# GpSimd gather schedule: pacing waits for the indirect loads and the first round of each pass peeled out of its loop

A Trainium2 kernel in raw Bass, reviewed for correctness before it was run.

## The reference

~~~python
import numpy as np
import jax
import jax.numpy as jnp
def _softmax(x, axis=-1):
    return jax.nn.softmax(x, axis=axis)
def _gelu(x):
    return jax.nn.gelu(x, approximate=True)
def _silu(x):
    return jax.nn.silu(x)
def _sigmoid(x):
    return jax.nn.sigmoid(x)
def _layernorm(x, axis=-1, eps=1e-05):
    m = jnp.mean(x, axis=axis, keepdims=True)
    v = jnp.var(x, axis=axis, keepdims=True)
    return (x - m) / jnp.sqrt(v + eps)
def _scatter_add(tgt, idx, src, axis=0):
    return tgt.at[idx].add(src)
def _segment_sum(src, seg, n):
    return jax.ops.segment_sum(src, seg, n)
kernel_name = 'mk_gnn_resnorm_d2_gnn_r32_e14e48'
def setup_inputs(seed: int=0):
    np.random.seed(seed)
    _w = jnp.asarray
    def _rec_inputs():
        import jax
        import jax.numpy as jnp
        _gk = jax.random.key(seed)
        x = -0.0005121 + 1.001 * jax.random.normal(jax.random.fold_in(_gk, 1), (3125, 64), jnp.float32)
        src = jax.random.randint(jax.random.fold_in(_gk, 2), (100000,), 0, 3125, jnp.int32)
        dst = jnp.minimum((3125 * jax.random.uniform(jax.random.fold_in(_gk, 3), (100000,)) ** 2.0).astype(jnp.int32), 99999)
        _o = jnp.argsort(dst, stable=True)
        src = src[_o]
        dst = dst[_o]
        edge_attr_3 = 0.000669165 + 0.999965 * jax.random.normal(jax.random.fold_in(_gk, 11), (100000, 3), jnp.float32)
        edge_weight1 = jax.random.uniform(jax.random.fold_in(_gk, 13), (100000, 1), jnp.float32, 0.0, 9.99999)
        return (x, src, dst, edge_attr_3, edge_weight1)
    x, src, dst, edge_attr_3, edge_weight1 = _rec_inputs()
    def _L0_gnn_setup():
        import jax, jax.numpy as jnp
        import numpy as np
        N, E, L, HEADS, HID = (50000, 18750, 4, 8, 128)
        IN_C, OUT_C = (64, 64)
        D_HEAD = HID // HEADS
        def _layer_norm(x, g, b, eps=1e-05):
            m = jnp.mean(x, axis=-1, keepdims=True)
            v = jnp.mean((x - m) ** 2, axis=-1, keepdims=True)
            return (x - m) * jax.lax.rsqrt(v + eps) * g + b
        def _transformer_conv(h, src, dst, Wq, bq, Wk, bk, Wv, bv, Ws, bs, Wbeta):
            n, f = h.shape
            q = (h @ Wq.T + bq)[dst].reshape(-1, HEADS, D_HEAD)
            k = (h @ Wk.T + bk)[src].reshape(-1, HEADS, D_HEAD)
            v = (h @ Wv.T + bv)[src].reshape(-1, HEADS, D_HEAD)
            alpha = jnp.sum(q * k, axis=-1) / float(np.sqrt(D_HEAD))
            amax = jax.ops.segment_max(alpha, dst, num_segments=n)
            ex = jnp.exp(alpha - amax[dst])
            denom = jax.ops.segment_sum(ex, dst, num_segments=n)
            a = ex / (denom[dst] + 1e-16)
            out = jax.ops.segment_sum((a[:, :, None] * v).reshape(-1, f), dst, num_segments=n)
            x_r = h @ Ws.T + bs
            beta = jax.nn.sigmoid(jnp.concatenate([out, x_r, out - x_r], axis=-1) @ Wbeta.T)
            return beta * x_r + (1.0 - beta) * out
        def _forward(x, src, dst, Wi, bi, Wq, bq, Wk, bk, Wv, bv, Ws, bs, Wbeta, ln_g, ln_b, W1, b1, W2, b2, Wo, bo):
            h = jax.nn.gelu(x @ Wi.T + bi, approximate=False)
            for i in range(L):
                res = h
                h = _transformer_conv(h, src, dst, Wq[i], bq[i], Wk[i], bk[i], Wv[i], bv[i], Ws[i], bs[i], Wbeta[i])
                h = _layer_norm(h + res, ln_g[i], ln_b[i])
                res = h
                f = jax.nn.gelu(h @ W1[i].T + b1[i], approximate=False) @ W2[i].T + b2[i]
                h = f + res
            return h @ Wo.T + bo
        key = jax.random.key(seed)
        ks = jax.random.split(key, 24)
        rn = lambda k, shp, s=0.05: jax.random.normal(k, shp, jnp.float32) * s
        x = jax.random.normal(ks[0], (N, IN_C), jnp.float32)
        edge_index = jax.random.randint(ks[1], (2, E), 0, N, dtype=jnp.int64)
        return {'x': x, 'edge_index': edge_index, 'Wi': rn(ks[2], (HID, IN_C)), 'bi': jnp.zeros((HID,), jnp.float32), 'Wq': rn(ks[3], (L, HID, HID)), 'bq': jnp.zeros((L, HID), jnp.float32), 'Wk': rn(ks[4], (L, HID, HID)), 'bk': jnp.zeros((L, HID), jnp.float32), 'Wv': rn(ks[5], (L, HID, HID)), 'bv': jnp.zeros((L, HID), jnp.float32), 'Ws': rn(ks[6], (L, HID, HID)), 'bs': jnp.zeros((L, HID), jnp.float32), 'Wbeta': rn(ks[7], (L, 1, 3 * HID)), 'ln_g': jnp.ones((L, HID), jnp.float32), 'ln_b': jnp.zeros((L, HID), jnp.float32), 'W1': rn(ks[8], (L, 4 * HID, HID)), 'b1': jnp.zeros((L, 4 * HID), jnp.float32), 'W2': rn(ks[9], (L, HID, 4 * HID)), 'b2': jnp.zeros((L, HID), jnp.float32), 'Wo': rn(ks[10], (OUT_C, HID)), 'bo': jnp.zeros((OUT_C,), jnp.float32)}
    _L0_gnn_all = _L0_gnn_setup()
    _L0_gnn_in = {k: v for k, v in _L0_gnn_all.items() if k in ('Wi', 'bi', 'Wq', 'bq', 'Wk', 'bk', 'Wv', 'bv', 'Ws', 'bs', 'Wbeta', 'ln_g', 'ln_b', 'W1', 'b1', 'W2', 'b2', 'Wo', 'bo')}
    del _L0_gnn_all
    def _L1_gnn_setup():
        import jax, jax.numpy as jnp
        import numpy as np
        N, E, DIN, DOUT, NB = (50000, 25000, 64, 64, 16)
        MAX_RADIUS = 10.0
        key = jax.random.key(seed)
        ks = jax.random.split(key, 16)
        x = jax.random.normal(ks[0], (N, DIN), dtype=jnp.float32)
        edge_index = jax.random.randint(ks[1], (2, E), 0, N, dtype=jnp.int64)
        edge_vec = jax.random.normal(ks[2], (E, 3), dtype=jnp.float32)
        edge_len = jax.random.uniform(ks[3], (E, 1), dtype=jnp.float32) * MAX_RADIUS
        def lin(k, fan_in, fan_out):
            b = 1.0 / np.sqrt(fan_in)
            kw, kb = jax.random.split(k)
            W = jax.random.uniform(kw, (fan_in, fan_out), minval=-b, maxval=b, dtype=jnp.float32)
            bias = jax.random.uniform(kb, (fan_out,), minval=-b, maxval=b, dtype=jnp.float32)
            return (W, bias)
        mw1, mb1 = lin(ks[4], 2 * DIN + NB, 2 * DOUT)
        mw2, mb2 = lin(ks[5], 2 * DOUT, DOUT)
        uw1, ub1 = lin(ks[6], DIN + DOUT, DOUT)
        uw2, ub2 = lin(ks[7], DOUT, DOUT)
        ln_g = jnp.ones((DOUT,), dtype=jnp.float32)
        ln_b = jnp.zeros((DOUT,), dtype=jnp.float32)
        return {'x': x, 'edge_index': edge_index, 'edge_vec': edge_vec, 'edge_len': edge_len, 'mw1': mw1, 'mb1': mb1, 'mw2': mw2, 'mb2': mb2, 'uw1': uw1, 'ub1': ub1, 'uw2': uw2, 'ub2': ub2, 'ln_g': ln_g, 'ln_b': ln_b}
    _L1_gnn_all = _L1_gnn_setup()
    _L1_gnn_in = {k: v for k, v in _L1_gnn_all.items() if k in ('mw1', 'mb1', 'mw2', 'mb2', 'uw1', 'ub1', 'uw2', 'ub2', 'ln_g', 'ln_b')}
    del _L1_gnn_all
    return {'x': x, 'src': src, 'dst': dst, 'edge_attr_3': edge_attr_3, 'edge_weight1': edge_weight1, 'L0_gnn_Wi': _L0_gnn_in['Wi'], 'L0_gnn_bi': _L0_gnn_in['bi'], 'L0_gnn_Wq': _L0_gnn_in['Wq'], 'L0_gnn_bq': _L0_gnn_in['bq'], 'L0_gnn_Wk': _L0_gnn_in['Wk'], 'L0_gnn_bk': _L0_gnn_in['bk'], 'L0_gnn_Wv': _L0_gnn_in['Wv'], 'L0_gnn_bv': _L0_gnn_in['bv'], 'L0_gnn_Ws': _L0_gnn_in['Ws'], 'L0_gnn_bs': _L0_gnn_in['bs'], 'L0_gnn_Wbeta': _L0_gnn_in['Wbeta'], 'L0_gnn_ln_g': _L0_gnn_in['ln_g'], 'L0_gnn_ln_b': _L0_gnn_in['ln_b'], 'L0_gnn_W1': _L0_gnn_in['W1'], 'L0_gnn_b1': _L0_gnn_in['b1'], 'L0_gnn_W2': _L0_gnn_in['W2'], 'L0_gnn_b2': _L0_gnn_in['b2'], 'L0_gnn_Wo': _L0_gnn_in['Wo'], 'L0_gnn_bo': _L0_gnn_in['bo'], 'L1_gnn_mw1': _L1_gnn_in['mw1'], 'L1_gnn_mb1': _L1_gnn_in['mb1'], 'L1_gnn_mw2': _L1_gnn_in['mw2'], 'L1_gnn_mb2': _L1_gnn_in['mb2'], 'L1_gnn_uw1': _L1_gnn_in['uw1'], 'L1_gnn_ub1': _L1_gnn_in['ub1'], 'L1_gnn_uw2': _L1_gnn_in['uw2'], 'L1_gnn_ub2': _L1_gnn_in['ub2'], 'L1_gnn_ln_g': _L1_gnn_in['ln_g'], 'L1_gnn_ln_b': _L1_gnn_in['ln_b']}
def reference(x, src, dst, edge_attr_3, edge_weight1, L0_gnn_Wi, L0_gnn_bi, L0_gnn_Wq, L0_gnn_bq, L0_gnn_Wk, L0_gnn_bk, L0_gnn_Wv, L0_gnn_bv, L0_gnn_Ws, L0_gnn_bs, L0_gnn_Wbeta, L0_gnn_ln_g, L0_gnn_ln_b, L0_gnn_W1, L0_gnn_b1, L0_gnn_W2, L0_gnn_b2, L0_gnn_Wo, L0_gnn_bo, L1_gnn_mw1, L1_gnn_mb1, L1_gnn_mw2, L1_gnn_mb2, L1_gnn_uw1, L1_gnn_ub1, L1_gnn_uw2, L1_gnn_ub2, L1_gnn_ln_g, L1_gnn_ln_b):
    import jax
    import jax.numpy as jnp
    def _L0_gnn_ref(x, edge_index, Wi, bi, Wq, bq, Wk, bk, Wv, bv, Ws, bs, Wbeta, ln_g, ln_b, W1, b1, W2, b2, Wo, bo):
        import jax, jax.numpy as jnp
        import numpy as np
        N, E, L, HEADS, HID = (50000, 18750, 4, 8, 128)
        IN_C, OUT_C = (64, 64)
        D_HEAD = HID // HEADS
        def _layer_norm(x, g, b, eps=1e-05):
            m = jnp.mean(x, axis=-1, keepdims=True)
            v = jnp.mean((x - m) ** 2, axis=-1, keepdims=True)
            return (x - m) * jax.lax.rsqrt(v + eps) * g + b
        def _transformer_conv(h, src, dst, Wq, bq, Wk, bk, Wv, bv, Ws, bs, Wbeta):
            n, f = h.shape
            q = (h @ Wq.T + bq)[dst].reshape(-1, HEADS, D_HEAD)
            k = (h @ Wk.T + bk)[src].reshape(-1, HEADS, D_HEAD)
            v = (h @ Wv.T + bv)[src].reshape(-1, HEADS, D_HEAD)
            alpha = jnp.sum(q * k, axis=-1) / float(np.sqrt(D_HEAD))
            amax = jax.ops.segment_max(alpha, dst, num_segments=n)
            ex = jnp.exp(alpha - amax[dst])
            denom = jax.ops.segment_sum(ex, dst, num_segments=n)
            a = ex / (denom[dst] + 1e-16)
            out = jax.ops.segment_sum((a[:, :, None] * v).reshape(-1, f), dst, num_segments=n)
            x_r = h @ Ws.T + bs
            beta = jax.nn.sigmoid(jnp.concatenate([out, x_r, out - x_r], axis=-1) @ Wbeta.T)
            return beta * x_r + (1.0 - beta) * out
        def _forward(x, src, dst, Wi, bi, Wq, bq, Wk, bk, Wv, bv, Ws, bs, Wbeta, ln_g, ln_b, W1, b1, W2, b2, Wo, bo):
            h = jax.nn.gelu(x @ Wi.T + bi, approximate=False)
            for i in range(L):
                res = h
                h = _transformer_conv(h, src, dst, Wq[i], bq[i], Wk[i], bk[i], Wv[i], bv[i], Ws[i], bs[i], Wbeta[i])
                h = _layer_norm(h + res, ln_g[i], ln_b[i])
                res = h
                f = jax.nn.gelu(h @ W1[i].T + b1[i], approximate=False) @ W2[i].T + b2[i]
                h = f + res
            return h @ Wo.T + bo
        src, dst = (edge_index[0], edge_index[1])
        return _forward(x, src, dst, Wi, bi, Wq, bq, Wk, bk, Wv, bv, Ws, bs, Wbeta, ln_g, ln_b, W1, b1, W2, b2, Wo, bo)
    def _L1_gnn_ref(x, edge_index, edge_vec, edge_len, mw1, mb1, mw2, mb2, uw1, ub1, uw2, ub2, ln_g, ln_b):
        import jax, jax.numpy as jnp
        import numpy as np
        N, E, DIN, DOUT, NB = (50000, 25000, 64, 64, 16)
        MAX_RADIUS = 10.0
        src, dst = (edge_index[0], edge_index[1])
        dist = edge_len[:, 0]
        centers = jnp.linspace(0.0, MAX_RADIUS, NB)
        width = (centers[1] - centers[0]) * 0.5
        rbf = jnp.exp(-(dist[:, None] - centers) ** 2 / (2.0 * width ** 2))
        msg_in = jnp.concatenate([x[src], x[dst], rbf], axis=-1)
        msg = jax.nn.silu(msg_in @ mw1 + mb1) @ mw2 + mb2
        agg = jax.ops.segment_sum(msg, dst, num_segments=x.shape[0])
        cnt = jax.ops.segment_sum(jnp.ones((dst.shape[0],), dtype=x.dtype), dst, num_segments=x.shape[0])
        agg = agg / jnp.maximum(cnt, 1.0)[:, None]
        upd_in = jnp.concatenate([x, agg], axis=-1)
        out = jax.nn.silu(upd_in @ uw1 + ub1) @ uw2 + ub2
        mu = out.mean(-1, keepdims=True)
        var = ((out - mu) ** 2).mean(-1, keepdims=True)
        out = (out - mu) * jax.lax.rsqrt(var + 1e-05) * ln_g + ln_b
        return out
    edge_index = jnp.stack([src, dst])
    x = _layernorm(x + _L0_gnn_ref(x, edge_index, L0_gnn_Wi, L0_gnn_bi, L0_gnn_Wq, L0_gnn_bq, L0_gnn_Wk, L0_gnn_bk, L0_gnn_Wv, L0_gnn_bv, L0_gnn_Ws, L0_gnn_bs, L0_gnn_Wbeta, L0_gnn_ln_g, L0_gnn_ln_b, L0_gnn_W1, L0_gnn_b1, L0_gnn_W2, L0_gnn_b2, L0_gnn_Wo, L0_gnn_bo), axis=-1)
    x = _layernorm(x + _L1_gnn_ref(x, edge_index, edge_attr_3, edge_weight1, L1_gnn_mw1, L1_gnn_mb1, L1_gnn_mw2, L1_gnn_mb2, L1_gnn_uw1, L1_gnn_ub1, L1_gnn_uw2, L1_gnn_ub2, L1_gnn_ln_g, L1_gnn_ln_b), axis=-1)
    return x
_drawn_inputs = setup_inputs
def setup_inputs(seed=0):
    import zlib
    import numpy as np
    out = dict(_drawn_inputs(seed))
    spreads = {'L0_gnn_bi': (0.0, 0.1),
     'L0_gnn_bq': (0.0, 0.8),
     'L0_gnn_bk': (0.0, 0.8),
     'L0_gnn_bv': (0.0, 0.1),
     'L0_gnn_bs': (0.0, 0.1),
     'L0_gnn_ln_g': (1.0, 0.2),
     'L0_gnn_ln_b': (0.0, 0.1),
     'L0_gnn_b1': (0.0, 0.1),
     'L0_gnn_b2': (0.0, 0.1),
     'L0_gnn_bo': (0.0, 0.1),
     'L1_gnn_ln_g': (1.0, 0.2),
     'L1_gnn_ln_b': (0.0, 0.1)}
    factors = {'edge_weight1': 8.0, 'L0_gnn_Wq': 2.845, 'L0_gnn_Wk': 2.912, 'L1_gnn_mb1': 5.833}
    for name, (base, spread) in spreads.items():
        noise = np.random.default_rng([zlib.crc32(name.encode()), seed]).standard_normal(out[name].shape)
        drawn = base * np.exp(spread * noise) if base else spread * noise
        out[name] = jnp.asarray(drawn.astype(out[name].dtype))
    for name, factor in factors.items():
        out[name] = (out[name] * factor).astype(out[name].dtype)
    return out
~~~

## The kernel before

This version passed the check below.

Parts that the change does not touch are left out, as marked.

~~~python
from contextlib import ExitStack
import numpy as np
import concourse.bass as bass
from concourse import mybir
F32 = mybir.dt.float32
BF16 = mybir.dt.bfloat16
I32 = mybir.dt.int32
ALU = mybir.AluOpType
ACT = mybir.ActivationFunctionType
X = mybir.AxisListType.X
P = 128
N = 3125
E = 100000
L = 4
HEADS, DH = 8, 16
HID = HEADS * DH
NB = -(-N // P)
NPAD = NB * P
TILES = -(-E // P) + 2
PLACES = -(-E // P) + NB - 1
CH = 16
RING = 4
CHUNKS = -(-PLACES // CH)
V = CHUNKS * CH
VC = -(-V // P)
FULL, REM = CHUNKS // RING, CHUNKS % RING
G = 4
NG = CH // G
VW = DH + 1
KVW = HID + HEADS * VW
BW = 5
NI = NB // BW
NT = -(-NB // 4)
GW = BW * P
GA = BW * HEADS * VW
HALF = GW // 2
BIG = 1.0e30
RW = P + 4
SPAN = TILES
HEAD = 512
NEAR = RING
ROUNDS = 4
LAST_PLACES = PLACES - (CHUNKS - 1) * CH
LAST_NG = -(-LAST_PLACES // G)
START = (RING - 1) * NG + 1
NBASIS = 16
STACK = P // NBASIS
HIDDEN = (4, 4, 6, 4, 6)
QS, BAND = 2 * HID, KVW
# ... lines 50 to 52 left out
XW = 65
FIN_W = P + 64 + XW + 1
ASKED = ((0, 0), (1, 0), (2, 0), (3, 0), (0, 1), (1, 1), (4, 0), (2, 1), (3, 1), (4, 1))
PARTS = ((0, 3), (3, 6), (6, 9), (9, 12), (12, 14), (14, 16))
WITHIN = [m for m, (_, end) in enumerate(PARTS) if end % G]
LAST_PARTS = [m for m, (first, _) in enumerate(PARTS) if first < LAST_PLACES]
LAST_HALVES = -(-LAST_PLACES // (CH // 2))
# ... lines 60 to 62 left out
def build_program(nc, a, out):
    with ExitStack() as ctx:
        def sb(name, shape, dt=F32):
            return ctx.enter_context(nc.sbuf_tensor(name, shape, dt))
        def sem(name):
            return ctx.enter_context(nc.semaphore(name))
        def sems(name, n):
            return [sem(f"{name}{k}") for k in range(n)]
        bank = [ctx.enter_context(nc.psum_tensor(f"bank{k}", [P, 512], F32)) for k in range(8)]
        kv_table = nc.dram_tensor("kv_table", [NPAD, KVW], F32, kind="Internal").ap()
        src_table = nc.dram_tensor("src_table", [NPAD, HID], F32, kind="Internal").ap()
        flat_dst = nc.dram_tensor("flat_dst", [VC * P * P + P], F32, kind="Internal").ap()
        flat_rst = nc.dram_tensor("flat_rst", [2, CH, VC * HEADS, RW], BF16, kind="Internal").ap()
        flat_len = nc.dram_tensor("flat_len", [VC * P * P], F32, kind="Internal").ap()
        flat_rel = nc.dram_tensor("flat_rel", [3, VC * P * P], BF16, kind="Internal").ap()
# ... lines 78 to 111 left out
        vec_qs = sb("vec_qs", [P, QS])
        vec_kv = sb("vec_kv", [P, KVW])
        vec1 = sb("vec1", [P, VEC1_W])
        w_o = sb("w_o", [P, 64])
# ... lines 116 to 118 left out
        u_2 = sb("u_2", [XW, 64])
        slots = sb("slots", [P, RING, CH, KVW])
        flat_slots = slots[:, :, :, :].rearrange("p a c k -> p (a c k)")
        idx = sb("idx", [P, RING, CH], I32)
# ... lines 123 to 142 left out
        at = [0]
        def node_tile(width):
            s = at[0]
            at[0] += width
            assert at[0] <= RING * CH * KVW
            return flat_slots[:, s:s + width]
        def rows_of(n, width=P):
            return node_tile(n * width).rearrange("p (b k) -> p b k", b=n)
        tsrc, t1, t2, dx = [rows_of(BW) for _ in range(4)]
        zT = [node_tile(GW) for _ in range(2)]
        assert at[0] <= CH * KVW
        kvst = rows_of(NB, KVW)
        assert at[0] >= (2 * CH + LAST_PLACES) * KVW
        g1 = [node_tile(4 * GW).rearrange("p (f k) -> p f k", f=4) for _ in range(2)][::-1]
        oh_f = oh[:, :, :, :].rearrange("p a c k -> p (a c k)")
# ... lines 158 to 214 left out
        su_terms, su_termsd, terms_in = sem("su_terms"), sem("su_termsd"), sems("terms_in", RING)
        in_ps, in_act, s_ps, q_ev, h_ev = sem("in_ps"), sem("in_act"), sem("s_ps"), sem("q_ev"), sem("h_ev")
        ld_q, ld_kv, f2_ps, su_far = sem("ld_q"), sem("ld_kv"), sem("f2_ps"), sem("su_far")
        wo_ps, wo_ev, x_new = sem("wo_ps"), sem("wo_ev"), sem("x_new")
# ... lines 219 to 230 left out
        act_req, act_ans = sem("act_req"), sem("act_ans")
        node_done, acc_zero = sem("node_done"), sem("acc_zero")
        idx_in = sems("idx_in", RING)
        kv_in = [sems(f"kv_in{k}_", NG) for k in range(RING)]
        slot_free = [sems(f"slot_free{k}_", NG) for k in range(RING)]
        oh_far = sem("oh_far")
        oh_made, sq_spread, ohT_made, q_spread = sem("oh_made"), sem("sq_spread"), sem("ohT_made"), sem("q_spread")
        spread_used, alpha_done, alpha_turned = sem("spread_used"), sem("alpha_done"), sem("alpha_turned")
        rcol_done, fwd_one, bwd_one = sem("rcol_done"), sem("fwd_one"), sem("bwd_one")
        rows_turned, rows_copied, carry_set = sem("rows_turned"), sem("rows_copied"), sem("carry_set")
        carries_packed = sem("carries_packed")
        f_done, b_done, cols_turned, cols_copied = sem("f_done"), sem("b_done"), sem("cols_turned"), sem("cols_copied")
        gap_done, shift_done, shift_spread, scale_done = sem("gap_done"), sem("shift_done"), sem("shift_spread"), sem("scale_done")
        fwd_two, bwd_two, max_done, arg_done = sem("fwd_two"), sem("bwd_two"), sem("max_done"), sem("arg_done")
        ex_done, ex_turned, w_done = sem("ex_done"), sem("ex_turned"), sem("w_done")
        acc_scaled, acc_done, part_ps = sem("acc_scaled"), sem("acc_done"), sem("part_ps")
        len_in, sq_done, rbf_done, ld_basis = sems("len_in", 2), sem("sq_done"), sem("rbf_done"), sem("ld_basis")
        silu_done, one_set = sem("silu_done"), sem("one_set")
        out_ready, out_sent = sem("out_ready"), sem("out_sent")
        counted = [sums_ready, deviations_ready, x_sums, x_devs, in_ps, in_act, s_ps, q_ev, h_ev, f2_ps, wo_ps, wo_ev, x_new, x_ps, x_out, src_ps, dst_ps, r_ps, pair_q, pair_s, a_ev, a_ps, acc_done, part_ps, acc_scaled, acc_zero, act_ans, act_req,
                   alpha_done, alpha_turned, arg_done, b_done, bwd_one, bwd_two, carries_packed,
                   carry_set, cols_copied, cols_turned, ex_done, ex_turned, f_done, ffn_act,
                   ffn_ps, fwd_one, fwd_two, gap_done, h_new, composed, composed_kept, mean_ready,
                   mean_ps, mean_out, hid_ps, hid_act, y_ps, y_ev, var_ready, var_ans, y_mid,
                   max_done, node_done, ohT_made, oh_far, oh_made, sq_spread, one_set,
                   out_ready, post, q_spread, rbf_done, rcol_done, rows_copied, rows_turned,
                   scale_done, shift_done, shift_spread, silu_done, spread_used, sq_done, t_in,
                   t_out, t_ps, w_done,
                   *[s for ring in slot_free for s in ring]]
        def is_last(i, k):
            return isinstance(i, int) and i == FULL and k == REM - 1
        def groups_of(i, k):
            return LAST_NG if is_last(i, k) else NG
        def counts_for(j, groups):
            return NG - j if j == groups - 1 else 1
        def turn_of(l, i, k, j=0):
            return l * (FULL + (k < REM - 1 or (k == REM - 1 and j < LAST_NG))) + i
        def after(l, i, k):
            return turn_of(l, i + (k + 1) // RING, (k + 1) % RING)
        def landed(l, i, k, j):
            lost = min(max((j + 1) * G - LAST_PLACES, 0), G) if k == REM - 1 else 0
            short = lost if isinstance(i, int) and i == FULL else 0
            a_pass = G * (FULL + (k < REM)) - lost
            return 16 * a_pass * l + (16 * G * (i + 1) - 16 * short if isinstance(i, int) else 16 * G * i + 16 * G)
        def bc(ap, n):
            return ap.unsqueeze(1).to_broadcast([ap.shape[0], n, ap.shape[1]])
# ... lines 277 to 285 left out
        def _(sp):
# ... lines 287 to 298 left out
            def stage_indices(k, l, i):
                c = RING * i + k
                sp.wait_ge(spread_used, START + NG * (l * CHUNKS + c - RING + 1))
                load_indices(k, c)
            def load_indices(k, c):
# ... lines 304 to 313 left out
            def load_keys(l):
                sp.dma_start(w_kv[:, :], a["w_kv"][bass.ds(l * P, P), :]).then_inc(ld_kv, 16)
                sp.dma_start(vec_kv[:, :], a["vec_kv"][bass.ds(l, 1), :].to_broadcast([P, KVW])).then_inc(ld_kv, 16)
            def load_layer(l):
                sp.wait_ge(h_new, START + 2 * NI * l)
# ... lines 319 to 322 left out
            def store_table(l):
                for i in range(NI):
                    sp.wait_ge(a_ev, START + NB * l + BW * (i + 1))
                    sp.dma_start(kv_table[i * GW:(i + 1) * GW, :].rearrange("(b p) k -> p b k", p=P),
                                 kvst[:, i * BW:(i + 1) * BW, :]).then_inc(tab_out, 16)
            def stage_first(l):
                sp.wait_ge(spread_used, START + NG * CHUNKS * l)
                for k in range(RING):
                    load_indices(k, k)
            def stage_layer(l):
                with sp.Fori(1, FULL) as i:
                    for k in range(RING):
                        stage_indices(k, l, i)
# ... lines 336 to 371 left out
            sp.wait_ge(su_far, 32)
            with sp.Fori(0, L - 1) as l:
                stage_layer(l)
                stage_first(l + 1)
                sp.wait_ge(a_ev, START + NB * (l + 1))
                load_keys(l + 1)
                sp.wait_ge(q_ev, START + NB * (l + 1))
                load_queries(l + 1)
                store_table(l + 1)
                load_layer(l + 1)
            stage_layer(L - 1)
            stage_first(L)
            sp.wait_ge(h_new, START + 2 * NI * L)
            sp.dma_start(m_1c, a["m_1c"].rearrange("p (q k) -> p q k", q=STACK)).then_inc(ld_basis, 16)
            sp.dma_start(fin, a["fin"]).then_inc(ld_basis, 16)
            for i in range(NI):
                sp.wait_ge(pair_s, START + 2 * (i + 1))
                sp.wait_ge(dst_ps, START + i + 1)
                sp.dma_start(src_table[i * GW:(i + 1) * GW, :].rearrange("(b p) k -> p b k", p=P),
                             kvst[:, i * BW:(i + 1) * BW, 0:HID]).then_inc(tab_out, 16)
            with sp.Fori(1, FULL) as i:
                for k in range(RING):
                    stage_indices(k, L, i)
            for k in range(REM):
                stage_indices(k, L, FULL)
            for i in range(NI - 1):
                sp.wait_ge(out_ready, START + i + 1)
                sp.dma_start(out[i * GW:(i + 1) * GW, :].rearrange("(b p) k -> p b k", p=P), out_rows[i]).then_inc(out_sent, 16)
            sp.wait_ge(out_ready, START + NI)
            full = (N // P) % BW
            lo = (NI - 1) * BW * P
            sp.dma_start(out[lo:lo + full * P, :].rearrange("(b p) k -> p b k", p=P), out_rows[NI - 1][:, 0:full, :]).then_inc(out_sent, 16)
            sp.dma_start(out[lo + full * P:N, :], out_rows[NI - 1][0:N - lo - full * P, full, :]).then_inc(out_sent, 16)
            sp.wait_ge(out_sent, 16 * (NI + 1))
        @block.gpsimd
        def _(pool):
            for s in counted:
                pool.sem_inc(s, START)
            pool.wait_ge(su_idx, 1)
            for c in range(VC):
                pool.indirect_dma_start(row_sets[:, c, :], None, a["edge_t"],
                                        bass.IndirectOffsetOnAxis(ap=vti[:, c:c + 1], axis=0)).then_inc(su_rows, 16)
            uses = [[pool.alloc_register(f"uses{k}_{j}") for j in range(NG)] for k in range(RING)]
            for k in range(RING):
                for j in range(NG):
                    pool.reg_mov(uses[k][j], 0)
            def gather_chunk(k, turn, l, table, width, places=CH):
                groups = -(-places // G)
                used = [pool.snap(uses[k][j]) for j in range(groups)]
                if k == 2:
                    pool.wait_ge(su_termsd, 48)
                if k == 3:
                    pool.wait_ge(su_rstd, 16 * 2 * HEADS)
                pool.wait_ge(tab_out, 16 * NI * (l + 1))
                pool.wait_ge(idx_in[k], 16 * (turn + 1))
                for j in range(groups):
                    if isinstance(turn, int):
                        pool.wait_ge(slot_free[k][j], START + turn)
                    else:
                        pool.wait_ge(slot_free[k][j], START + used[j])
                        pool.reg_add(uses[k][j], uses[k][j], 1)
                    for t in range(j * G, min((j + 1) * G, places)):
                        pool.indirect_dma_start(slots[:, k, t, 0:width], None, table,
                                                bass.IndirectOffsetOnAxis(ap=idx[:, k, t:t + 1], axis=0))\
                            .then_inc(kv_in[k][j], 16)
            def gather_rest(l, table, width):
                for k in range(REM):
                    gather_chunk(k, turn_of(l, FULL, k), l, table, width, min(CH, PLACES - (RING * FULL + k) * CH))
            with pool.Fori(0, L) as l:
                with pool.Fori(0, FULL) as i:
                    for k in range(RING):
                        gather_chunk(k, turn_of(l, i, k), l, kv_table, KVW)
                gather_rest(l, kv_table, KVW)
            with pool.Fori(0, FULL) as i:
                for k in range(RING):
                    gather_chunk(k, turn_of(L, i, k), L, src_table, HID)
            gather_rest(L, src_table, HID)
            def root(sums, out, nth):
                pool.wait_ge(var_ans, START + 2 * nth)
                pool.tensor_tensor(guarded[:, :], sums, eps[:, :], ALU.add).then_inc(var_ans, 1)
                pool.wait_ge(var_ans, START + 2 * nth + 1)
                pool.tensor_tensor(out, guarded[:, :], half_power[:, :], ALU.pow).then_inc(var_ans, 1)
            pool.wait_ge(acc_done, START + CH * (L * CHUNKS + CHUNKS - 3))
            for i in range(NI):
                pool.memset(hidden[i][64:XW, :], 1.0).then_inc(hid_one, 1)
            for nth, (i, m) in enumerate(ASKED):
                pool.wait_ge(var_ready, START + nth + 1)
                root(var_of[2 * i + m], inv_of[2 * i + m], nth)
        @block.scalar
        def _(act):
            def turned_onehots(g, j, groups=NG):
                act.wait_ge(sq_spread, START + NG * g + j + 1)
                act.wait_ge(q_spread, START + NG * g + max(j - 1, 0))
                act.activation(ohT[:, j % 2, :, :].rearrange("p a b -> p (a b)"), bank[j % 2][:, :], ACT.Relu,
                               bias=miss[:, 0:1], scale=-1.0).then_inc(ohT_made, counts_for(j, groups))
            def onehots(l, g, k, prior, halves):
                act.wait_ge(acc_done, START + CH * (l * CHUNKS + prior))
                for half in range(halves):
                    skipped = 2 - halves if half == halves - 1 else 0
                    for t in range(half * CH // 2, (half + 1) * CH // 2):
                        act.activation(oh[:, k % 2, t, :], iota[:, :], ACT.Abs, bias=rel_e[:, bass.ds((prior + 1) * CH + t, 1)],
                                       scale=-1.0).then_inc(oh_far, 1 + (skipped * CH // 2 if t == (half + 1) * CH // 2 - 1 else 0))
                    tiles = oh[:, k % 2, half * CH // 2:(half + 1) * CH // 2, :]
                    act.wait_ge(oh_far, START + CH * (l * (CHUNKS - 1) + prior) + (half + 1) * CH // 2)
                    act.activation(tiles, tiles, ACT.Relu, bias=1.0, scale=-1.0).then_inc(oh_made, 1 + skipped)
            def attend_step(l, i, k, ahead):
                g = l * CHUNKS + RING * i + k
                groups = groups_of(i, k + 1)
                act.wait_ge(rows_turned, START + g + 1)
                act.wait_ge(f_done, START + g)
                act.wait_ge(gap_done, START + g)
                act.copy(f_in[:, :, :, 1:CH + 1], bank[5][0:1, 0:2 * P].rearrange("p (a h t) -> p a h t", a=2, t=CH))\
                    .then_inc(rows_copied, 1)
                act.wait_ge(b_done, START + g)
                act.copy(b_in[:, :, :, 0:CH], bank[5][0:1, 2 * P:4 * P].rearrange("p (a h t) -> p a h t", a=2, t=CH))\
                    .then_inc(rows_copied, 1)
                if ahead:
                    turned_onehots(g + 1, 0, groups)
                act.wait_ge(cols_turned, START + g + 1)
                act.wait_ge(bwd_two, START + g)
                act.copy(icol[:, :], bank[5][:, 0:2]).then_inc(cols_copied, 1)
                if ahead:
# ... lines 494 to 500 left out
                if ahead:
                    for j in range(2, groups):
                        turned_onehots(g + 1, j, groups)
                    onehots(l, g + 1, k + 1, RING * i + k, LAST_HALVES if is_last(i, k + 1) else 2)
            def load_lengths(c, k):
                act.wait_ge(q_spread, START + NG * (L * CHUNKS + c - 1))
# ... lines 507 to 530 left out
            def silu(g, k, j, groups):
                act.wait_ge(spread_used, START + NG * g + j + 1)
                s = slots[:, k, j * G:(j + 1) * G, HID:2 * HID]
                act.activation(s, s, ACT.Silu).then_inc(silu_done, counts_for(j, groups))
            def deviation(out, width, sums=st[5]):
                return act.activation(out[:, :], sums[:, :], ACT.Sqrt, bias=eps[:, 0:1], scale=1.0 / width)
            def start_rows():
                act.wait_ge(ld_rows, 48)
# ... lines 539 to 542 left out
            def keep_rows(l):
                for n in range(NT):
                    k = min(4, NB - 4 * n)
                    act.wait_ge(r_ps, START + NT * l + n + 1)
                    act.copy(h[:, 4 * n:4 * n + k, :], bank[n % 2][:, 0:k * P].rearrange("p (b k) -> p b k", b=k))\
# ... lines 548 to 579 left out
            def layer(l, last):
                keep_rows(l)
                for j in range(NG):
                    turned_onehots(l * CHUNKS, j)
                with act.Fori(0, FULL // ROUNDS) as i:
                    for turn in range(ROUNDS):
                        for k in range(RING):
                            attend_step(l, i * ROUNDS + turn, k, True)
                for k in range(REM):
                    attend_step(l, FULL, k, k < REM - 1)
# ... lines 590 to 617 left out
            act.wait_ge(ld_const, 16 * 10)
            with act.Fori(0, L - 1) as l:
                layer(l, False)
            layer(L - 1, True)
            load_lengths(0, 0)
# ... lines 623 to 625 left out
            turned_onehots(L * CHUNKS, 1)
            with act.Fori(0, FULL) as i:
                for k in range(RING):
                    message_step(i, k, True)
# ... lines 630 to 639 left out
            def squares(i, m):
                n = 2 * i + m
                if m == 0:
                    act.wait_ge(y_ps, START + i + 1)
                else:
                    act.wait_ge(y_mid, START + i + 1)
                act.wait_ge(var_ready, START + ASKED.index((i, m)))
                for b in range(BW):
                    ins = act.activation(waste_sq[:, b, :], y_rows[i][:, b, :] if m else y_ps_of[i][:, b, :], ACT.Square, scale=0.125,
                                         accum_out=var_of[n][:, b:b + 1])
                ins.then_inc(var_ready, 1)
            C = CHUNKS - 2
# ... lines 652 to 678 left out
        def _(pe):
            def spread_terms(g, turn, k, j, groups=NG):
                pe.wait_ge(terms_in[k], 16 * (turn + 1))
                pe.wait_ge(ohT_made, START + NG * g + max(j - 1, 0))
                pe.matmul(bank[j % 2][:, :], spread[:, j, :], terms[:, k, :], start=True, stop=True)\
                    .then_inc(sq_spread, counts_for(j, groups))
            def rows(g, k, j, blocks, basis=None, groups=NG):
                pe.wait_ge(ohT_made, START + NG * g + j + 1)
                pe.wait_ge(spread_used, START + NG * g + max(j - 1, 0))
                for t in range(G):
                    o = bank[2 + j % 2][:, t * P:(t + 1) * P]
                    mm = pe.matmul(o, ohT[:, j % 2, t, :], qs[:, blocks[j * G + t], 0:HID],
                                   start=True, stop=basis is None)
                    if basis is not None:
                        q, half = (j * G + t) // (CH // STACK), (j * G + t) % (CH // STACK)
                        mm = pe.matmul(o, rbf[:, k % 2, half, :], m_1c[:, q, :],
                                       start=False, stop=True)
                mm.then_inc(q_spread, counts_for(j, groups))
            def add_up(g, k, j, width, done, base, last=False):
                pe.wait_ge(done, START + NG * base + j + 1)
                pe.wait_ge(oh_made, START + 2 * g + j // 2 + 1)
                parts = LAST_PARTS if last else range(len(PARTS))
                for t in range(j * G, min((j + 1) * G, PARTS[parts[-1]][1])):
                    part = next(m for m in parts if PARTS[m][0] <= t < PARTS[m][1])
                    first, end = PARTS[part]
                    if t == first:
                        pe.wait_ge(acc_done, START + CH * g + (PARTS[part - 2][1] if part > 1 else PARTS[part - 2][1] - CH))
                    o = (t - first) * HEADS * VW
                    mm = pe.matmul(bank[6 + part % 2][:, o:o + width], oh[:, k % 2, t, :], slots[:, k, t, HID:HID + width],
                                   start=True, stop=True)
                    if t % G == G - 1 or (last and t == LAST_PLACES - 1):
                        mm.then_inc(slot_free[k][j], 1)
                    elif t == end - 1:
                        mm.then_inc(part_ps, len(WITHIN) if last else 1)
            def keep_busy(times):
                for _ in range(times):
# ... lines 715 to 722 left out
            def turn_ends(g):
# ... lines 724 to 728 left out
                mm.then_inc(rows_turned, 1)
            def attend_step(l, i, k, ahead, last_layer=False):
                c = RING * i + k
                g = l * CHUNKS + c
                n, kn, turn_n = g + 1, (k + 1) % RING, after(l, i, k)
                last, groups = is_last(i, k), groups_of(i, k + 1)
                if ahead:
                    blocks = block_numbers(c + 1)
                    spread_terms(n, turn_n, kn, 0, groups)
                pe.wait_ge(carries_packed, START + g + 1)
                pe.wait_ge(rows_copied, START + 2 * g + 2)
                pe.matmul(bank[5][:, 0:1], c_row[:, 0, :], ones[0:1, 0:1], start=True, stop=True)
# ... lines 741 to 776 left out
                add_up(g, k, 3, HEADS * VW, w_done, g)
            def front(g, turn, k, blocks, basis=None):
                spread_terms(g, turn, k, 0)
                spread_terms(g, turn, k, 1)
# ... lines 781 to 827 left out
            def queries(l):
                pe.wait_ge(ld_q, 32 * (l + 1))
                pe.wait_ge(a_ev, START + NB * (l + 1))
                for b in range(NB):
                    pe.wait_ge(q_ev, START + NB * l + max(b - 1, 0))
                    rows_b = hT[b // BW][:, b % BW * P:(b % BW + 1) * P]
                    pe.matmul(bank[6 + b % 2][:, 0:QS], rows_b, w_qs[:, :], start=True, stop=True).then_inc(s_ps, 1)
# ... lines 835 to 857 left out
            def contract(l, i, between=None):
                r = NI * l + i
                for s in range(2):
                    pe.wait_ge(h_new, START + 2 * r)
                    if i == 0 and s == 1:
                        pe.wait_ge(acc_done, START + CH * CHUNKS * (l + 1))
                    for f in range(4):
                        pe.wait_ge(ffn_act, START + 8 * r + 2 * f + s + 1)
# ... lines 866 to 877 left out
            def turn_x(i):
                pe.wait_ge(x_new, START + i + 1)
                pe.wait_ge(t_out, START + 2 * NI * (L - 1) + 2 * min(i + 3, NI))
                pe.wait_ge(pair_s, START + 2 * i)
                pe.wait_ge(ffn_act, START + 8 * NI * (L - 1) + min(8 * (i + 2) + 6, 8 * NI))
                for b in range(BW):
                    mm = pe.transpose(bank[b // 4][0:XW, (b % 4) * P:(b % 4 + 1) * P], xn[:, i * BW + b, :], ident[:, :])
                mm.then_inc(x_ps, 1)
            def pairs(i):
# ... lines 887 to 891 left out
                pe.wait_ge(pair_q, START + 2 * i)
                pe.wait_ge(wo_ev, START + min(i + 2, NI))
                for b in range(BW):
                    mm = pe.matmul(bank[7 if b < 4 else 4][:, b % 4 * P:(b % 4 + 1) * P], xT[:, (i * BW + b) * P:(i * BW + b + 1) * P],
# ... lines 896 to 932 left out
            LAST = L - 1
# ... lines 934 to 975 left out
            def hide_x(i):
                pe.wait_ge(hid_act, START + 2 * max(i - 1, min(i, 1)))
                if i == 2:
                    pe.wait_ge(acc_done, START + CH * CHUNKS * (L + 1))
                for part in range(2):
                    pe.matmul(hidden_ps(i, part), u_1[:, :], xT_flag[:, span(i, part)], start=True, stop=False)
# ... lines 982 to 993 left out
            C = CHUNKS - 2
# ... lines 995 to 1023 left out
        def _(dve):
# ... lines 1025 to 1087 left out
            def onehots(g, k, c, half, halves=2):
                H = CH // 2
                dve.tensor_tensor(oh[:, k % 2, half * H:(half + 1) * H, :], bc(count[:, :], H),
                                  bcl(rel_e[:, bass.ds(c * CH + half * H, H)], P), ALU.is_equal)\
                    .then_inc(oh_made, 2 - half if half == halves - 1 else 1)
            def add_place(g, l, i, k, t, blocks, width):
                part = next(m for m in range(len(PARTS)) if PARTS[m][0] <= t < PARTS[m][1])
                first, end = PARTS[part]
                last = is_last(i, k)
                if t == first and (end % G == 0 or (last and end == LAST_PLACES)):
                    j = (end - 1) // G
                    dve.wait_ge(slot_free[k][j], START + turn_of(l, i, k, j) + 1)
                elif t == first:
                    dve.wait_ge(part_ps, START + len(WITHIN) * g + WITHIN.index(part) + 1)
                dve.wait_ge(acc_done, START + CH * g + t)
                a_t, o = acc[:, blocks[t], 0:width], (t - first) * HEADS * VW
                dve.tensor_tensor(a_t, a_t, bank[6 + part % 2][:, o:o + width], ALU.add)\
                    .then_inc(acc_done, CH - t if last and t == LAST_PLACES - 1 else 1)
            def add_part(g, l, i, k, part, blocks, width):
                for t in range(*PARTS[part]):
                    add_place(g, l, i, k, t, blocks, width)
            def block_numbers(c):
                return loaded(c, mybir.EngineType.DVE)
            def multiply(g, l, i, k, j):
# ... lines 1112 to 1115 left out
                dve.tensor_tensor(keys, keys, bank[2 + j % 2][:, :].rearrange("p (t k) -> p t k", t=G),
                                  ALU.mult).then_inc(spread_used, counts_for(j, groups))
            def sum_heads(g, k, j, groups=NG):
                dve.wait_ge(spread_used, START + NG * g + j + 1)
                dve.tensor_reduce(alpha[:, :, j * G:(j + 1) * G].rearrange("p h t -> p t h"),
                                  slots[:, k, j * G:(j + 1) * G, 0:HID].rearrange("p t (h d) -> p t h d", h=HEADS),
# ... lines 1122 to 1132 left out
            def carries(g, c):
                dve.wait_ge(carry_set, START + g + 1)
                dve.wait_ge(cols_turned, START + g)
                dve.wait_ge(carries_packed, START + g)
                dve.wait_ge(rows_copied, START + 2 * g + 1)
                dve.tensor_tensor_scan(f_out[:, :, :].rearrange("p h t -> p (h t)"),
# ... lines 1139 to 1147 left out
                dve.wait_ge(b_done, START + g + 1)
                dve.tensor_copy(c_row[:, :, :].rearrange("p a (h t) -> p a h t", h=HEADS), c_out).then_inc(carries_packed, 1)
                dve.tensor_tensor(gap[:, :], f_in[:, 0, :, 0], b_out[:, :, 0], ALU.subtract).then_inc(gap_done, 1)
                dve.wait_ge(gap_done, START + g + 1)
# ... lines 1152 to 1154 left out
            def attend_step(l, i, k, ahead, step=None):
# ... lines 1156 to 1172 left out
                dve.wait_ge(scale_done, START + g + 1)
                dve.wait_ge(acc_done, START + CH * g)
                a_0 = acc[:, blocks[0], :].rearrange("p (h k) -> p h k", h=HEADS)
                dve.tensor_tensor(a_0, a_0, bcl(scale[:, :], VW), ALU.mult).then_inc(acc_scaled, 1)
# ... lines 1177 to 1184 left out
                def weigh(j):
                    vals = slots[:, k, j * G:(j + 1) * G, HID:KVW].rearrange("p t (h k) -> p t h k", h=HEADS)
                    dve.tensor_tensor(vals, vals, bcl(exs[:, j * G:(j + 1) * G, :], VW), ALU.mult).then_inc(w_done, counts_for(j, groups))
                def add(*places):
                    for t in places:
                        add_place(g, l, i, k, t, blocks, HEADS * VW)
# ... lines 1191 to 1233 left out
            def messages(g, i, k, j):
# ... lines 1235 to 1237 left out
                dve.tensor_tensor(slots[:, k, j * G:(j + 1) * G, HID:2 * HID], slots[:, k, j * G:(j + 1) * G, 0:HID],
                                  bank[2 + j % 2][:, :].rearrange("p (t k) -> p t k", t=G), ALU.add)\
                    .then_inc(spread_used, counts_for(j, groups))
            def message_step(i, k, ahead):
                c = RING * i + k
# ... lines 1243 to 1252 left out
                if ahead > 1:
                    dve.wait_ge(slot_free[k][1], START + turn_of(L, i, k, 1) + 1)
                    onehots(n + 1, k, c + 2, 0, LAST_HALVES if is_last(i, k + 2) else 2)
                if ahead:
# ... lines 1257 to 1275 left out
            def begin_layer(l, step):
                dve.wait_ge(ld_q, 32 * (l + 1))
                for b in range(NB):
                    dve.wait_ge(s_ps, START + NB * l + b + 1)
                    dve.tensor_tensor(qs[:, b, :], bank[6 + b % 2][:, 0:QS], vec_qs[:, :], ALU.add).then_inc(q_ev, 1)
                dve.memset(f_out[:, :, :], -BIG).then_inc(node_done, 1)
                dve.wait_ge(r_ps, START + NT * (l + 1))
                dve.memset(acc[:, :, :], 0.0).then_inc(acc_zero, 1)
                onehots(l * CHUNKS, 0, 0, 0)
                onehots(l * CHUNKS, 0, 0, 1)
# ... lines 1286 to 1288 left out
                step(dve.tensor_tensor(w12[:, :], w[1], w[2], ALU.subtract))
                dve.wait_ge(q_ev, START + NB * (l + 1))
                for b in range(NB):
                    ins = dve.scalar_tensor_tensor(out=waste[:, b % BW, :], in0=qs[:, b, HID:2 * HID], scalar=1.0, in1=w12[:, :],
                                                   op0=ALU.mult, op1=ALU.mult, accum_out=logit[:, 1, b:b + 1])
                    if b % BW == BW - 1:
                        step(ins)
                dve.wait_ge(acc_zero, START + l + 1)
                dve.wait_ge(node_done, START + l + 1)
                for j in range(NG):
# ... lines 1299 to 1367 left out
            def finish_group(l, i, step, last):
                if not last:
                    projected_keys(l + 1, i)
                    return
                dve.wait_ge(sums_ready, START + NI * l + min(i + 3, NI))
                new_x(i, step)
                if i > 0:
                    destinations(i - 1)
            def layer(l, last):
# ... lines 1377 to 1383 left out
                for k in range(REM):
                    attend_step(l, FULL, k, k < REM - 1, step)
                dve.wait_ge(acc_done, START + CH * CHUNKS * (l + 1))
                if last:
                    dve.tensor_scalar(xn[:, :, 64], acc[:, :, DH], 0.5, None, ALU.is_ge)
# ... lines 1389 to 1406 left out
            K_BEGIN = 1 + NI
            K_LAYER, K_LAST = 1 + 10 * NI, 6 * NI
# ... lines 1409 to 1460 left out
            dve.memset(slots[:, :, :, 2 * HID:2 * HID + 1], 1.0).then_inc(one_set, 1)
            dve.memset(acc[:, :, :], 0.0).then_inc(acc_zero, 1)
            dve.wait_ge(one_set, START + 1)
            dve.wait_ge(acc_zero, START + L + 1)
            onehots(L * CHUNKS, 0, 0, 0)
            onehots(L * CHUNKS, 0, 0, 1)
# ... lines 1467 to 1484 left out
            C = CHUNKS - 2
            g = L * CHUNKS + C
            def take_mean(i, added):
                assert (CHUNKS - 2) * CH + added >= min((i + 1) * BW + TILES - 3, PLACES)
                dve.wait_ge(acc_done, START + CH * g + added)
                step(dve.tensor_scalar(logit[:, 0, group(i)], acc[:, group(i), HID], 1.0, None, ALU.max))
                step(dve.reciprocal(beta[:, group(i)], logit[:, 0, group(i)]))
# ... lines 1492 to 1537 left out
RBF_WIDTH = (10.0 / (NBASIS - 1)) * 0.5
RBF_SCALE = -1.0 / (2.0 * RBF_WIDTH ** 2)
def lay_out(inp):
# ... lines 1541 to 1551 left out
    T = lambda w: w.transpose(0, 2, 1)
# ... lines 1553 to 1569 left out
    a["fin"] = np.concatenate([m["mw2"].T, m["uw1"][64:128], np.tile(m["mb2"][:, None], (1, XW)), m["ub1"][:, None]], 1)
# ... lines 1571 to 1575 left out
    a["iota"] = np.tile(np.arange(P, dtype=np.float32), (P, 1))
# ... lines 1577 to 1584 left out
    a["centers"] = np.tile(-np.linspace(0.0, 10.0, NBASIS, dtype=np.float32), STACK)[:, None]
    return {k: np.ascontiguousarray(v) for k, v in a.items()}
def kernel(**inputs):
# ... lines 1588 to 1592 left out
    aps = {k: nc.dram_tensor(f"in_{k}", v.shape, mybir.dt.from_np(v.dtype), kind="ExternalInput").ap() for k, v in laid.items()}
    out = nc.dram_tensor("out_0", (N, 64), F32, kind="ExternalOutput").ap()
# ... lines 1595 to 1598 left out
~~~

## The change

The change spreads the GpSimd gathers of table rows over the attention and message steps, so that they are no longer issued as soon as a slot falls free. Inside a pass, `paced` ties each group of four places to the progress of the chunk four back (`acc_done`) or two back (`spread_used`). At the head of layers 1 to 3, `paced_head` ties the first four chunks to the milestones of the layer's start: queries, cleared accumulator, first product, first carries, first sums. The first round of every pass has no predecessor within that pass, so `gather_pass` peels it off and runs the loop from 1.

~~~diff
--- before.py
+++ after.py
@@ -414,9 +414,27 @@
             uses = [[pool.alloc_register(f"uses{k}_{j}") for j in range(NG)] for k in range(RING)]
             for k in range(RING):
                 for j in range(NG):
                     pool.reg_mov(uses[k][j], 0)
-            def gather_chunk(k, turn, l, table, width, places=CH):
+            def paced(gth, t):
+                if t in (0, 4, 8):
+                    pool.wait_ge(acc_done, START + CH * (gth - RING) + {0: G, 4: CH - G, 8: CH}[t])
+                elif t == 12:
+                    pool.wait_ge(spread_used, START + NG * (gth - 2) + 2)
+            def paced_head(l, k, t):
+                if (k, t) in ((0, 4), (0, 8), (0, 12)):
+                    pool.wait_ge(q_ev, START + NB * l + 7 * t // G)
+                elif (k, t) == (1, 0):
+                    pool.wait_ge(q_ev, START + NB * (l + 1))
+                elif (k, t) == (1, 4):
+                    pool.wait_ge(acc_zero, START + l + 1)
+                elif (k, t) == (2, 0):
+                    pool.wait_ge(spread_used, START + NG * CHUNKS * l + 1)
+                elif (k, t) == (2, 8):
+                    pool.wait_ge(carries_packed, START + CHUNKS * l + 1)
+                elif (k, t) in ((3, 0), (3, 8)):
+                    pool.wait_ge(acc_done, START + CH * CHUNKS * l + (G if t == 0 else CH - G))
+            def gather_chunk(k, turn, l, table, width, places=CH, i=None, headed=False):
                 groups = -(-places // G)
                 used = [pool.snap(uses[k][j]) for j in range(groups)]
                 if k == 2:
                     pool.wait_ge(su_termsd, 48)
@@ -424,8 +442,12 @@
                     pool.wait_ge(su_rstd, 16 * 2 * HEADS)
                 pool.wait_ge(tab_out, 16 * NI * (l + 1))
                 pool.wait_ge(idx_in[k], 16 * (turn + 1))
                 for j in range(groups):
+                    if i is not None:
+                        paced(l * CHUNKS + RING * i + k, j * G)
+                    if headed:
+                        paced_head(l, k, j * G)
                     if isinstance(turn, int):
                         pool.wait_ge(slot_free[k][j], START + turn)
                     else:
                         pool.wait_ge(slot_free[k][j], START + used[j])
@@ -435,18 +457,20 @@
                                                 bass.IndirectOffsetOnAxis(ap=idx[:, k, t:t + 1], axis=0))\
                             .then_inc(kv_in[k][j], 16)
             def gather_rest(l, table, width):
                 for k in range(REM):
-                    gather_chunk(k, turn_of(l, FULL, k), l, table, width, min(CH, PLACES - (RING * FULL + k) * CH))
-            with pool.Fori(0, L) as l:
-                with pool.Fori(0, FULL) as i:
+                    gather_chunk(k, turn_of(l, FULL, k), l, table, width, min(CH, PLACES - (RING * FULL + k) * CH), FULL)
+            def gather_pass(l, table, width, headed):
+                for k in range(RING):
+                    gather_chunk(k, turn_of(l, 0, k), l, table, width, headed=headed)
+                with pool.Fori(1, FULL) as i:
                     for k in range(RING):
-                        gather_chunk(k, turn_of(l, i, k), l, kv_table, KVW)
-                gather_rest(l, kv_table, KVW)
-            with pool.Fori(0, FULL) as i:
-                for k in range(RING):
-                    gather_chunk(k, turn_of(L, i, k), L, src_table, HID)
-            gather_rest(L, src_table, HID)
+                        gather_chunk(k, turn_of(l, i, k), l, table, width, i=i)
+                gather_rest(l, table, width)
+            gather_pass(0, kv_table, KVW, False)
+            with pool.Fori(1, L) as l:
+                gather_pass(l, kv_table, KVW, True)
+            gather_pass(L, src_table, HID, False)
             def root(sums, out, nth):
                 pool.wait_ge(var_ans, START + 2 * nth)
                 pool.tensor_tensor(guarded[:, :], sums, eps[:, :], ALU.add).then_inc(var_ans, 1)
                 pool.wait_ge(var_ans, START + 2 * nth + 1)
~~~

## The check

The check is the build for the chip, then a run in the instruction-level simulator with its race detector on. The run must end, and the outputs must be finite and agree with the reference within bounds. The ways it can end:

A. it passes
B. a data race: two accesses to the same memory (SBUF, PSUM or DRAM) that nothing orders, a PSUM bank conflict among them
C. a semaphore race: a wait that different increments can meet, or an increment or clear that is not ordered with a wait and can change what the wait sees
D. deadlock or hang: instructions wait on each other for ever, whether the build finds the cycle, the simulator stops, or the run times out
E. NaN or inf turns up in an output or on the way
F. wrong values: finite, but they differ from the reference by more than the check allows
G. a read of memory that was never written or still holds another tile's data, or an access out of bounds
H. the build refuses the kernel: no space, an operand or instruction that the hardware rules do not allow, or a check of the builder such as low-precision accumulation
I. the chip stops the program with an error

## The review, before the run

Constants: `NB` 25, `PLACES` 806, `CHUNKS` 51, `FULL` 12, `REM` 3, `LAST_PLACES` 6, `LAST_NG` 2, `START` 13, `L` 4. The last chunk of a pass sits in ring slot k=2 and has groups 0 and 1 only.

**Pacing in the loops, deadlock.** Chunk `gth` waits for sums of chunk `gth-4` and for the second product of chunk `gth-2`. The visible steps look ahead by one chunk in the gathered rows, and every gather they need is issued earlier on Pool. There is no cycle. Only full chunks are named, even at `i=FULL`, so 16 per chunk in `acc_done` and 4 in `spread_used` are right. All the new semaphores are in `counted`, so the `START` offset holds.

**Head pacing.** `q_ev` runs from 25·l to 25·(l+1) in `begin_layer(l)`, and the waits ask 7, 14, 21 and 25. `acc_zero` rises once per layer, before the first multiply. The chunk-2 and chunk-3 waits name events of chunk 0, whose rows are already requested. Safe.

**Slot reuse.** The `uses` registers now lag. The peeled round and `gather_rest` of pass 0 have an int `turn`, which skips `reg_add`. At `i=1` of pass 0 the wait is therefore `START + 0` instead of `START + 1`. In layers 1 to 3 the registers of k=0 are two behind.

This does not race, because the pacing is stronger:
- Group 0 waits until place 3 is added, which needs the `part_ps` of the matmul at t=5. The Trainium skill's "TensorE: Matmul & The Clock Gate" says matmuls end in program order, so reads t=0..3 are over.
- Group 1 waits for place 11, hence `slot_free[k][2]`.
- Groups 2 and 3 follow all 16 places.
- At a layer's head, `tab_out` follows `kvst`, which follows all sums of the previous layer.

**Int branch of `gather_chunk`.** This is the place that deserves the least trust. `pool.wait_ge(slot_free[k][j], START + turn)` uses one `turn` for every j, and the callers compute `turn_of(l, i, k)` with the default `j=0`. Before the change, int turns occurred only in the final `gather_rest(L, ...)`. There k=2 has two groups, for which j=0 counts correctly.

Now `gather_pass(L, src_table, HID, False)` calls `gather_chunk(2, turn_of(L, 0, 2), ...)` with all four groups. `turn_of(4, 0, 2)` is 4·(12+1)+0 = 52, an int, so groups 2 and 3 also wait for `START + 52`.

The increments come from `add_up`. On the last chunk, `range(j * G, min((j + 1) * G, PARTS[parts[-1]][1]))` ends at 6, so j=2 and j=3 add nothing. `slot_free[2][2]` and `slot_free[2][3]` rise 12 per layer, 48 after four layers. DVE's own waits agree: `turn_of(l, i, k, j)` gives 12·l+i for these groups.

The missing four increments could only come from k=2 in rounds 0 to 3 of the message pass, and round 0 needs this very gather. Pool stops at chunk 2, group 2, of the message pass with the semaphore at 61 against 65. PE, DVE and ACT then wait for rows that are never requested, and SP waits for outputs. The old code was right because each `uses[k][j]` counted its own group.

Other peeled rounds: pass 0 waits for `START + 0`, harmless. k=0, k=1 and groups 0 and 1 of k=2 have 52 in the message pass. k=3 asks 48 and has 48. `idx_in[2]` is loaded 13 times a pass, so 16·53 is right.

**Values, shapes, bounds.** Tables, indices, widths and `kv_in` counts are unchanged. More expressions and three unrolled bodies on Pool put some pressure on registers, a small risk at build.

Chances: A 3%, B 3%, C 1%, D 90%, E 0.5%, F 0.5%, G 0.5%, H 1%, I 0.5%.

Forecast: D.

## The result

The version deadlocked.

~~~text
DeadlockException: Deadlock detected!
simulate(): machine quiescent with 19 timeline(s) still parked — deadlock:
  core 0 I-15747: parked on DeviceAcquire { device: Engine { engine: PE, component: WAIT_STAGE }, role: OTHER, parts: DeviceParts { mask: 65535, mode: 0 } }
  core 0 I-15747: parked on SemWait { wait: SyncWait { sync_type: semaphore, id: 244, ant_name: Some("acc_done"), wait_mode: sem_ge_reg, wait_value: None, wait_reg: Some("PE_tmp_15744") }, receive_overhead_ns: 29 }
  core 0 I-15748: parked on DeviceAcquire { device: Engine { engine: PE, component: WAIT_STAGE }, role: OTHER, parts: DeviceParts { mask: 65535, mode: 0 } }
  core 0 I-15749: parked on DeviceAcquire { device: Engine { engine: PE, component: WAIT_STAGE }, role: OTHER, parts: DeviceParts { mask: 65535, mode: 0 } }
  core 0 I-15751: parked on DeviceAcquire { device: Engine { engine: PE, component: WAIT_STAGE }, role: OTHER, parts: DeviceParts { mask: 65535, mode: 0 } }
  core 0 I-2678: parked on SemWait { wait: SyncWait { sync_type: semaphore, id: 207, ant_name: Some("slot_free2_2"), wait_mode: sem_ge_imm, wait_value: Some(65), wait_reg: None }, receive_overhead_ns: 8 }
  core 0 I-30382: parked on SemWait { wait: SyncWait { sync_type: semaphore, id: 191, ant_name: Some("kv_in2_2"), wait_mode: sem_ge_reg, wait_value: None, wait_reg: Some("DVE_tmp_30378") }, receive_overhead_ns: 11 }
  core 0 I-31544: parked on SemWait { wait: SyncWait { sync_type: semaphore, id: 218, ant_name: Some("spread_used"), wait_mode: sem_ge_reg, wait_value: None, wait_reg: Some("SP_tmp_533") }, receive_overhead_ns: 0 }
  core 0 I-32246: parked on DeviceAcquire { device: Engine { engine: Activation, component: WAIT_STAGE }, role: OTHER, parts: DeviceParts { mask: 65535, mode: 0 } }
  core 0 I-9962: parked on SemWait { wait: SyncWait { sync_type: semaphore, id: 218, ant_name: Some("spread_used"), wait_mode: sem_ge_reg, wait_value: None, wait_reg: Some("Activation_tmp_9949") }, receive_overhead_ns: 8 }
  core 0 I-9964: parked on DeviceAcquire { device: Engine { engine: Activation, component: WAIT_STAGE }, role: OTHER, parts: DeviceParts { mask: 65535, mode: 0 } }
  Core 0: DVE waits for PL, PL waits for PE, PE waits for DVE.
  The program has branches, so an instruction said to be still to come may never run.
  Core 0: DVE is stuck at I-30382 (RegisterAlu, just before kernel.py:1262): kv_in2_2 (Sem191) is 3072 and must be >= 3136. PL I-2679 (DMACopy, kernel.py:456) would add 16, but comes 1 instruction after I-2678, where PL is stuck; 7 more instructions would add to it.
[cut]
~~~

## The repair

A later version passed the same check. Against the failing version:

~~~diff
--- before.py
+++ after.py
@@ -441,19 +441,19 @@
                 if k == 3:
                     pool.wait_ge(su_rstd, 16 * 2 * HEADS)
                 pool.wait_ge(tab_out, 16 * NI * (l + 1))
                 pool.wait_ge(idx_in[k], 16 * (turn + 1))
                 for j in range(groups):
                     if i is not None:
                         paced(l * CHUNKS + RING * i + k, j * G)
                     if headed:
                         paced_head(l, k, j * G)
-                    if isinstance(turn, int):
+                    if isinstance(turn, int) and i == FULL:
                         pool.wait_ge(slot_free[k][j], START + turn)
                     else:
                         pool.wait_ge(slot_free[k][j], START + used[j])
                         pool.reg_add(uses[k][j], uses[k][j], 1)
                     for t in range(j * G, min((j + 1) * G, places)):
                         pool.indirect_dma_start(slots[:, k, t, 0:width], None, table,
                                                 bass.IndirectOffsetOnAxis(ap=idx[:, k, t:t + 1], axis=0))\
                             .then_inc(kv_in[k][j], 16)
             def gather_rest(l, table, width):
~~~

## Why

The fault is the pair of new peeled call and old branch in `gather_chunk`. `gather_pass(L, src_table, HID, False)` runs its first round as `gather_chunk(k, turn_of(l, 0, k), ...)` with `l` equal to 4, so `turn` is a Python int. It therefore takes the branch `if isinstance(turn, int):`, which waits with `pool.wait_ge(slot_free[k][j], START + turn)`. One `turn`, computed with the default `j=0`, serves all four groups.

For ring slot k=2 the groups do not have equal histories. The last chunk of a pass has `LAST_PLACES` 6 and `LAST_NG` 2, so it uses groups 0 and 1 only. `turn_of` counts 12 + 1 uses a pass for those groups and 12 for groups 2 and 3. `turn_of(4, 0, 2)` with j=0 is 4·13 = 52, so the wait is 13 + 52 = 65. That is the tool's `slot_free2_2` with `wait_value: Some(65)`. The four earlier passes raise that semaphore by 48, which by the code's count leaves it at 61. The print does not show its value.

The DVE line agrees. `landed(4, i, 2, 2)` has `lost` 4, so `a_pass` is 48 and the threshold in round 0 is 16·48·4 + 64 = 3136. `kv_in2_2` is 3072, exactly the four finished passes.

Order of the code in the message pass:
- On Pool the `slot_free` wait (I-2678) stands one instruction before the first indirect load of the group (I-2679).
- On DVE the wait for `kv_in2_2` stands before the later `add_place` increments of `acc_done`.
- On PE the wait for `acc_done`, where it is parked, comes before the matmuls that would raise `slot_free[2][2]` again. Those need the rows of this load.

So DVE waits for Pool, Pool for PE and PE for DVE, as the tool says. The missing four increments could come only from rounds 0 to 3 of this pass, and round 0 needs the stuck load. ACT and SP are parked on `spread_used`.

The former code was safe. Its int turns came only from the last `gather_rest(L, ...)`, where k=2 has just groups 0 and 1 and the j=0 count is right. All other gathers used a register per group.

The repair is the one condition `isinstance(turn, int) and i == FULL`. The peeled rounds leave `i` as `None`, so they now wait on `used[j]` and add to `uses[k][j]`. For groups 2 and 3 of k=2 the register holds (1 + 11) + 3·12 = 48 at the message pass. The wait becomes 61, which the semaphore has reached. This is a cure: 48 is the true number of earlier releases and 61 is `START` plus that number, not a loosened bound.

The repair does not restore exact counts everywhere. `gather_rest(0, ...)` still has an int `turn` and adds nothing to the registers. For k=0, k=1 and groups 0 and 1 of k=2 they then stay one behind, for example 51 instead of 52 at the message pass. The pacing waits and `tab_out` appear to give the order there, and the repaired run passed with the race detector on. Passing `j` to `turn_of` in the int branch would also give 48 here (not run).

`paced` and `paced_head` play no part. Neither acts on the stuck chunk, since `i` is `None` and `headed` is False, and both stay in the version that passed. The prints do not settle which `acc_done` wait holds PE, since its threshold is in a register.

## On a chip

The chip would hang as well, since the wait asks for a count that the program cannot reach before the load behind it. The count follows from the code, and the Trainium skill's page "Debugging Trainium Hangs" lists unsatisfiable semaphore waits among the causes of hangs at kernel level. No run on a chip is shown.

## The review in hindsight

The review named the cause and the letter. The deciding step was to ask which groups the single value serves: "one `turn` for every j, and the callers compute `turn_of(l, i, k)` with the default `j=0`". It then counted 48 releases against a demand for 52 and gave "the semaphore at 61 against 65", which matches the printed wait value.

It also compared the old int callers with the new one, which explains why an unchanged line became wrong.

One small flaw lies in the account of the aftermath. It says "SP waits for outputs", but the tool shows SP parked on `spread_used`. The visible `stage_indices` in the message pass waits for `spread_used` and stands before the `out_ready` waits, so the code showed this before any run.

## What to carry to other kernels

When a round is peeled out of a hardware loop, its index becomes a Python constant, so check every `isinstance(..., int)` branch that it now enters. Ask which callers that branch was right for, and recompute its wait for the new one. Where a ring slot is split into groups and the last chunk is short, count releases for each group; a count taken from group 0 is too high for groups which the short chunk skips. A per-group register that some branch does not advance must be counted again too.
